# A change to a kernel

A Trainium2 kernel in Tile. Each change is traced through the code before it is run; then its result is given, and at the end why.

## The inputs

From the reference program:

~~~python
kernel_name = 'mk_sandwich_d4_jaxref_r8_0198a7'
~~~

The reference program's inputs, by name, type and shape:

~~~text
L0_attn_x: float32 [8, 256, 128]
L0_attn_w_q: float32 [128, 1024]
L0_attn_w_k: float32 [128, 1024]
L0_attn_w_v: float32 [128, 2048]
L0_attn_w_a: float32 [128, 16]
L0_attn_w_b: float32 [128, 16]
L0_attn_w_g: float32 [128, 2048]
L0_attn_w_out: float32 [2048, 128]
L0_attn_A_log: float32 [16]
L0_attn_dt_bias: float32 [16]
L0_attn_conv_q: float32 [1024, 4]
L0_attn_conv_k: float32 [1024, 4]
L0_attn_conv_v: float32 [2048, 4]
L0_attn_norm_w: float32 [128]
L0_ffn_wqkv: float32 [2, 128, 1536]
L0_ffn_q_scale: float32 [2, 64]
L0_ffn_k_scale: float32 [2, 64]
L0_ffn_wo: float32 [2, 512, 128]
L0_ffn_ln_g: float32 [2, 128]
L0_ffn_ln_b: float32 [2, 128]
L0_ffn_w1: float32 [2, 128, 682]
L0_ffn_b1: float32 [2, 682]
L0_ffn_w2: float32 [2, 341, 128]
L0_ffn_b2: float32 [2, 128]
L1_attn_W1_q: float32 [64, 256]
L1_attn_W2_q: float32 [64, 256]
L1_attn_W1_k: float32 [64, 128]
L1_attn_W2_k: float32 [64, 128]
L1_attn_Wv: float32 [128, 128]
L1_attn_bv: float32 [128]
L1_attn_Wo: float32 [128, 128]
L1_attn_bo: float32 [128]
L1_ffn_w1_w: float32 [512, 128]
L1_ffn_w1_s: float32 [512]
L1_ffn_w2_w: float32 [512, 128]
L1_ffn_w2_s: float32 [512]
L1_ffn_h1_w: float32 [512, 512]
L1_ffn_h1_s: float32 [512]
L1_ffn_h2_w: float32 [512, 512]
L1_ffn_h2_s: float32 [512]
L1_ffn_w3_w: float32 [128, 512]
L1_ffn_w3_s: float32 [128]
L2_attn_Wq: float32 [128, 1024]
L2_attn_Wk: float32 [128, 1024]
L2_attn_Wv: float32 [128, 1024]
L2_attn_Wo: float32 [1024, 128]
L2_ffn_gate_W: float32 [128, 8]
L2_ffn_gate_b: float32 [8]
L2_ffn_expert_W: float32 [8, 128, 128]
L2_ffn_expert_b: float32 [8, 128]
L3_attn_ln1_w: float32 [128]
L3_attn_ln1_b: float32 [128]
L3_attn_ln2_w: float32 [128]
L3_attn_ln2_b: float32 [128]
L3_attn_m1_W_in: float32 [512, 128]
L3_attn_m1_conv_w: float32 [256, 4]
L3_attn_m1_conv_b: float32 [256]
L3_attn_m1_W_xp: float32 [136, 256]
L3_attn_m1_W_dt: float32 [256, 8]
L3_attn_m1_dt_b: float32 [256]
L3_attn_m1_A_log: float32 [256, 64]
L3_attn_m1_D: float32 [256]
L3_attn_m1_W_out: float32 [128, 256]
L3_attn_m2_W_in: float32 [512, 128]
L3_attn_m2_conv_w: float32 [256, 4]
L3_attn_m2_conv_b: float32 [256]
L3_attn_m2_W_xp: float32 [136, 256]
L3_attn_m2_W_dt: float32 [256, 8]
L3_attn_m2_dt_b: float32 [256]
L3_attn_m2_A_log: float32 [256, 64]
L3_attn_m2_D: float32 [256]
L3_attn_m2_W_out: float32 [128, 256]
L3_ffn_w_gate: int32 [384, 128]
L3_ffn_w_up: int32 [384, 128]
L3_ffn_w_down: int32 [128, 384]
~~~

## The kernel

This version passes the check below. Parts that the changes do not touch are left out, as marked.

~~~python
from contextlib import ExitStack
import numpy as np
import concourse.bass as bass
import concourse.tile as tile
from concourse import mybir
F32 = mybir.dt.float32
BF16 = mybir.dt.bfloat16
I32 = mybir.dt.int32
AF = mybir.ActivationFunctionType
ALU = mybir.AluOpType
AX = mybir.AxisListType
PSUM = bass.MemoryType.PSUM
P = 128
NB = 8
L = 256
NT = NB * L // P
D = 128
EPS = 1e-5
NEG = -1e30
LEVELS = (1, 2, 4, 8, 16, 32)
LOG1P = (
    1.0, -0.49999892711639404, 0.33329710364341736, -0.24951615929603577,
# ... lines 23 to 27 left out
    row, col = i[:, None], i[None, :]
# ... lines 29 to 119 left out
class Ctx:
    def __init__(self, tc, I, es):
        self.tc, self.nc, self.I = tc, tc.nc, I
        self.const = es.enter_context(tc.tile_pool(name="const", bufs=1))
        self.small = es.enter_context(tc.tile_pool(name="small", bufs=4))
        self.turn = 0
    def load(self, name, shape, pool=None, ap=None, dtype=F32, bcast=False, eng=None):
        pool = pool or self.const
        t = pool.tile(shape, dtype, name="w_" + name)
        ap = self.I[name] if ap is None else ap
        if bcast:
            ap = ap.partition_broadcast(P)
        (eng or self.nc.sync).dma_start(out=t, in_=ap)
        return t
    def evac(self, out, in_, eng=None):
        if eng is None:
            self.turn ^= 1
            eng = "sv"[self.turn]
        if eng == "s":
            self.nc.scalar.copy(out, in_)
        else:
            self.nc.vector.tensor_copy(out, in_)
    def rsqrt(self, out, in_, bias, scale=1.0):
        self.nc.scalar.activation(out, in_, AF.Sqrt, bias=bias, scale=scale)
        self.nc.vector.reciprocal(out, out)
    def layernorm(self, dst, src, n):
        nc = self.nc
        st = self.small.tile([P, n, 6], F32, name="ln_st")
        mv = self.small.tile([P, n, 2], F32, name="ln_mv")
        rs = self.small.tile([P, n], F32, name="ln_rs")
        for i in range(n):
            nc.vector.bn_stats(out=st[:, i, :], in_=src[:, i, :])
            nc.vector.bn_aggr(out=mv[:, i, :], in_=st[:, i, :])
        self.rsqrt(rs, mv[:, :, 1], self.eps)
        for i in range(n):
            nc.vector.tensor_scalar(dst[:, i, :], src[:, i, :], mv[:, i, 0:1], rs[:, i:i + 1], ALU.subtract, ALU.mult)
    def add_normed(self, pool, y, i0, n):
        t = pool.tile([P, n, D], F32, name="yn")
        self.layernorm(t, y, n)
        xs = self.x[:, i0:i0 + n, :]
        self.nc.gpsimd.tensor_tensor(xs, xs, t, ALU.add)
    def normed_T(self, pool, psum, dst, off, keep=None, tag="a", xtag=None):
        nc = self.nc
        if off:
            nc.gpsimd.memset(dst[:, :, 0:off], 0.0)
        for g in range(NT // 4):
            xn = keep[:, 4 * g:4 * g + 4, :] if keep is not None else pool.tile([P, 4, D], F32, name="xn", tag=xtag or "xn")
            self.layernorm(xn, self.x[:, 4 * g:4 * g + 4, :], 4)
            self.transposed(psum, dst[:, 2 * g:2 * g + 2, off:off + L], xn, tag)
    def transposed(self, psum, dst, src, tag="a"):
        ps = psum.tile([P, 512], F32, name="ps_t", tag=tag)
        for j in range(4):
            self.nc.tensor.transpose(ps[:, j * P:(j + 1) * P], src[:, j, :], self.ident)
        self.evac(dst, ps.rearrange("p (b t) -> p b t", t=L))
    def softplus(self, pool, out, z, n, name):
        nc = self.nc
        u = pool.tile([P, n], F32, name=name + "_u")
        acc = pool.tile([P, n], F32, name=name + "_acc")
        nc.scalar.activation(u, z, AF.Abs)
        nc.scalar.activation(u, u, AF.Exp, scale=-1.0)
        nc.vector.tensor_scalar(acc, u, LOG1P[-1], None, ALU.mult)
        for c in LOG1P[-2::-1]:
            nc.vector.scalar_tensor_tensor(acc, acc, c, u, ALU.add, ALU.mult)
        nc.vector.scalar_tensor_tensor(out, z, 0.0, acc, ALU.max, ALU.add)
def over(ap, n, axis):
    a = ap.unsqueeze(axis)
    s = list(a.shape)
    s[axis] = n
    return a.to_broadcast(s)
def l0_attn(k):
    nc, I, x = k.nc, k.I, k.x
    R2, H4, C2 = range(2), range(4), range(2)
    HALF = (slice(0, 64), slice(64, 128))
    with ExitStack() as es:
        w = es.enter_context(k.tc.tile_pool(name="l0a_w", bufs=1))
        raw = es.enter_context(k.tc.tile_pool(name="l0a_raw", bufs=1))
        s1 = es.enter_context(k.tc.tile_pool(name="l0a_s1", bufs=1))
        s2 = es.enter_context(k.tc.tile_pool(name="l0a_s2", bufs=2))
        s3 = es.enter_context(k.tc.tile_pool(name="l0a_s3", bufs=3))
        psum = es.enter_context(k.tc.tile_pool(name="l0a_ps", bufs=2, space=PSUM))
        psum2 = es.enter_context(k.tc.tile_pool(name="l0a_ps2", bufs=3, space=PSUM))
        def pa():
            return psum.tile([P, 512], F32, name="ps_a", tag="a")
        def pb():
            return psum2.tile([P, 2, 512], F32, name="ps_b", tag="b")
        after = k.load("c_after", [P, P], w)
        causal, ident16 = w.tile([P, P], BF16, name="causal"), w.tile([P, P], BF16, name="ident16")
# ... lines 207 to 209 left out
        levels, ident64 = k.load("c_levels", [P, len(LEVELS), 64], w), k.load("c_ident64", [P, 64], w)
# ... lines 211 to 214 left out
        wk = [w.tile([P, 4, 2048], F32, name=f"wk{h}", tag="wk") for h in range(2)]
        wg = [w.tile([P, 1024], F32, name=f"wg{h}", tag="wg") for h in range(2)]
        wo = [w.tile([P, 8, D], F32, name=f"wo{h}", tag="wo") for h in range(2)]
        def weights(h):
            for j in range(4):
                sl = slice(j * 512, (j + 1) * 512)
                wr = raw.tile([P, 512], F32, name="wr")
                nc.sync.dma_start(out=wr, in_=I["l0a_w"][h, :, sl])
                for tap in range(4):
                    cv = raw.tile([P, 512], F32, name="cv", bufs=2)
                    nc.scalar.dma_start(out=cv, in_=I["l0a_conv"][h, tap, sl].partition_broadcast(P))
                    nc.vector.tensor_tensor(wk[h][:, tap, sl], wr, cv, ALU.mult)
            nc.sync.dma_start(out=wg[h], in_=I["l0a_wg"][:, h * 1024:(h + 1) * 1024])
            nc.sync.dma_start(out=wo[h], in_=I["l0a_wout"][8 * h:8 * h + 8].rearrange("h p d -> p h d"))
            nc.vector.tensor_scalar(wo[h], wo[h], norm_w, None, ALU.mult)
        xT = s1.tile([P, NB, 3 + L], F32, name="xT")
        k.normed_T(s2, psum, xT, 3, xtag="gU")
        weights(0)
        def gates(name):
            return s1.tile([P, NT, 16], F32, name=name)
        beta, g, eG, eGd = gates("beta"), gates("g"), gates("eG"), gates("eGd")
        ps = pa()
# ... lines 237 to 243 left out
        flat = "p i h -> p (i h)"
# ... lines 245 to 248 left out
        ps = pa()
# ... lines 250 to 256 left out
        ysb = s1.tile([P, NT, D], F32, name="ysb")
        Yfs = []
        for j in C2:
            t = s1.tile([P, 8, P], F32, name=f"Yf{j}")
            nc.gpsimd.memset(t[64:128, :, 0:64], 0.0)
            Yfs.append(t)
        def slots(ap):
            return ap.rearrange("p (r s) -> p s r", r=2)
        def pairs(ap):
            return ap.rearrange("p (s r) -> p s r", r=2)
        def prepare(h2, b, c, o):
            i, h0 = 2 * b + c, 8 * h2
            qk = s2.tile([P, 2, 8, 64], F32, name="qk")
            v = s3.tile([P, 8, P], F32, name="v")
# ... lines 271 to 280 left out
            var = s1.tile([P, 5, 8, 64], F32, name="var")
            sq = var[:, 0:2].rearrange("p a h d -> p (a h d)")
            nc.gpsimd.tensor_tensor(sq, qkf, qkf, ALU.mult)
            rr = s2.tile([P, 2, 8], F32, name="rr")
            nc.vector.tensor_reduce(rr, var[:, 0:2], AX.X, ALU.add)
            k.rsqrt(rr, rr, k.eps6)
            cf = s2.tile([P, 5, 8], F32, name="cf")
# ... lines 288 to 300 left out
            if c == 0:
                o["kd"] = s2.tile([P, 8, 64], F32, name="kd")
# ... lines 303 to 305 left out
            T = s2.tile([P, 4, 3, P], F32, name="T")
            todo = [(T[:, p, n, :], n, p) for n in range(3) for p in H4]
            dsts = [T[:, :, n, :] for n in range(3)]
            if c:
                o["T2"] = T2 = s1.tile([P, 4, 2, P], F32, name="T2")
# ... lines 311 to 316 left out
            E = s1.tile([P, 8, P], F32, name="E")
            pe = pb()
            for r in R2:
                gh = g[:, i, h0 + 4 * r:h0 + 4 * r + 4]
                gU = s2.tile([P, 4, P], F32, name="gU")
# ... lines 322 to 340 left out
            o["M"] = M = s2.tile([P, 8, P], F32, name="M")
            o["Q"] = Q = s2.tile([P, 8, P], F32, name="Q")
# ... lines 343 to 346 left out
        def blocks(ps, at, lhs, rhs):
            for first in R2:
                for p in H4:
                    for hf in R2:
                        r = first ^ hf
                        nc.tensor.matmul(
                            ps[HALF[hf], r, at + p * 64:at + (p + 1) * 64], lhs[HALF[hf], 4 * r + p, :], rhs(HALF[hf], 4 * r + p),
                            start=True, stop=True,
                        )
        def inverses(os, Yf):
            XY, Z = {}, {}
            for n in range(len(LEVELS)):
                last = n == len(LEVELS) - 1
                for c in C2:
                    Ps = s2.tile([P, 8, 64], F32, name="Ps")
                    nc.gpsimd.tensor_tensor(Ps, os[c]["M"][:, :, 0:64], over(levels[:, n, :], 8, 1), ALU.mult)
                    ps = pb()
                    if n == 0:
                        t = XY[c] = s3.tile([P, 2, 8, 64], F32, name="XY")
# ... lines 366 to 368 left out
                    else:
                        X = XY[c][:, 0]
                        blocks(ps, 0, Ps, lambda rows, h: X[rows, h, :])
                        Z[c] = s2.tile([P, 8, 64], F32, name="Z")
# ... lines 373 to 375 left out
                for c in C2:
                    X, Y = XY[c][:, 0], XY[c][:, 1]
# ... lines 378 to 392 left out
            for c in C2:
# ... lines 394 to 396 left out
                Z[c] = s2.tile([P, 8, 64], F32, name="Z")
# ... lines 398 to 403 left out
        def outputs(h2, b, c, o, Yf, S):
# ... lines 405 to 407 left out
            if c:
                ps = pb()
                for p in H4:
                    for r in R2:
                        nc.tensor.matmul(ps[:, r, p * P:(p + 1) * P], o["T2"][HALF[r], p, 1, :], S[HALF[r], p, :], start=True, stop=True)
                nc.vector.tensor_tensor(v, ps.rearrange(heads, t=P), v, ALU.add)
            ps = pb()
            for h in range(8):
                nc.tensor.matmul(ps[:, h // 4, (h % 4) * P:(h % 4 + 1) * P], Yf[:, h, :], v[:, h, :], start=True, stop=True)
            dl = s2.tile([P, 8, P], F32, name="dl")
            nc.scalar.copy(dl.rearrange("p h t -> p (h t)"), ps.rearrange("p r c -> p (r c)"))
            if c == 0:
                ps = pa()
                for p in H4:
                    for r in R2:
                        nc.tensor.matmul(ps[HALF[r], p * P:(p + 1) * P], o["kd"][:, 2 * p + r, :], dl[:, 4 * r + p, :], start=True, stop=True)
                k.evac(S.rearrange("p h t -> p (h t)"), ps)
            po = pb()
            for h in range(8):
                r, p = divmod(h, 4)
                nc.tensor.matmul(po[:, r, p * P:(p + 1) * P], Q[:, h, :], dl[:, h, :], start=True, stop=c == 0)
                if c:
                    nc.tensor.matmul(po[:, r, p * P:(p + 1) * P], o["T2"][HALF[r], p, 0, :], S[HALF[r], p, :], start=False, stop=True)
            pg = pb()
            for r in R2:
                nc.tensor.matmul(pg[:, r, :], xT[:, b, 3 + c * P:3 + (c + 1) * P], wg[h2][:, r * 512:(r + 1) * 512], start=True, stop=True)
            gate = s2.tile([P, 8, P], F32, name="gate")
            nc.scalar.activation(gate.rearrange("p h t -> p (h t)"), pg.rearrange("p r c -> p (r c)"), AF.Silu)
            osq = s1.tile([P, 8, P], F32, name="osq", tag="E")
            nc.scalar.activation(osq.rearrange("p h t -> p (h t)"), po.rearrange("p r c -> p (r c)"), AF.Square)
            rs = s2.tile([P, 8], F32, name="rs")
# ... lines 439 to 443 left out
            yT = s2.tile([P, 8, P], F32, name="yT", tag="dl")
            for r in R2:
                ps = pa()
                for p in H4:
                    nc.tensor.transpose(ps[:, p * P:(p + 1) * P], gate[:, 4 * r + p, :], k.ident)
                k.evac(yT[:, 4 * r:4 * r + 4, :].rearrange("p h t -> p (h t)"), ps)
            ps = pa()
            for h in range(8):
                nc.tensor.matmul(ps[:, 0:D], yT[:, h, :], wo[h2][:, h, :], start=h == 0, stop=h == 7)
            if h2 == 0:
                k.evac(ysb[:, i, :], ps[:, 0:D])
            else:
                nc.vector.tensor_tensor(ysb[:, i, :], ps[:, 0:D], ysb[:, i, :], ALU.add)
        for h2 in range(2):
            if h2:
                weights(1)
            for b in range(NB):
                os = [{}, {}]
                S = s2.tile([P, 4, P], F32, name="S")
# ... lines 463 to 469 left out
def load_l0_ffn(k, pool):
# ... lines 471 to 476 left out
    for l in range(2):
        w = {}
        for n, shape in (("wqkv", [P, 1536]), ("wo", [P, 4, D]), ("w1", [P, 768]), ("w2", [P, 3, D])):
            w[n] = pool.tile(shape, F32, name=f"w_l0f_{n}{l}")
            k.nc.sync.dma_start(out=w[n], in_=k.I["l0f_" + n][l])
        w["qs"] = pool.tile([P, 2, 64], F32, name=f"w_l0f_qs{l}")
        k.nc.scalar.dma_start(out=w["qs"], in_=k.I["l0f_qs"][l].partition_broadcast(P))
        k.l0f.append(w)
def l0_ffn(k):
    nc, I = k.nc, k.I
    with ExitStack() as es:
        s1 = es.enter_context(k.tc.tile_pool(name="l0f_s1", bufs=1))
        s2 = es.enter_context(k.tc.tile_pool(name="l0f_s2", bufs=2))
        psum = es.enter_context(k.tc.tile_pool(name="l0f_ps", bufs=4, space=PSUM))
        psum2 = es.enter_context(k.tc.tile_pool(name="l0f_ps2", bufs=2, space=PSUM))
        def pa():
            return psum.tile([P, 512], F32, name="ps_a", tag="a")
        def pb():
            return psum2.tile([P, 1024], F32, name="ps_b", tag="b")
        y = s1.tile([P, NT, D], F32, name="y")
        for gq in range(4):
            k.layernorm(y[:, 4 * gq:4 * gq + 4], k.x[:, 4 * gq:4 * gq + 4], 4)
        hT = s1.tile([P, NB, L + 1], F32, name="hT")
        nc.gpsimd.memset(hT[64:128, :, 0:1], 0.0)
        tabs = []
        for l in range(2):
            tb, qs = s1.tile([P, 2, 2, 2, 64], F32, name=f"tab{l}"), k.l0f[l]["qs"]
# ... lines 504 to 507 left out
        def attention(l, b):
            w, tb = k.l0f[l], tabs[l]
            V = s2.tile([P, 2, 512], F32, name="V")
            T = s2.tile([P, 2, 4, 2, P], F32, name="T", tag="T")
            for c in range(2):
                lhsT = hT[:, b, c * P:(c + 1) * P]
                qk = s2.tile([P, 2, 8, 64], F32, name="qk")
                for j in range(3):
                    ps = pa()
                    nc.tensor.matmul(ps, lhsT, w["wqkv"][:, j * 512:(j + 1) * 512], start=True, stop=True)
                    k.evac(qk[:, j].rearrange("p h d -> p (h d)") if j < 2 else V[:, c, :], ps)
                sq = s2.tile([P, 2, 8, 64], F32, name="sq", tag="sq")
                nc.gpsimd.tensor_tensor(sq, qk, qk, ALU.mult)
                rn = s2.tile([P, 2, 8], F32, name="rn")
                nc.vector.tensor_reduce(rn, sq, AX.X, ALU.add)
# ... lines 523 to 528 left out
                t2 = s2.tile([P, 2, 8, 64], F32, name="t2", tag="sq")
                for d, e in ((0, 32), (32, 0)):
                    nc.gpsimd.tensor_tensor(t2[:, :, :, d:d + 32], qk[:, :, :, e:e + 32], over(tb[:, c, 1, :, d:d + 32], 8, 2), ALU.mult)
                nc.vector.tensor_tensor(qk, qk, over(tb[:, c, 0], 8, 2), ALU.mult)
                nc.vector.tensor_tensor(qk, qk, t2, ALU.add)
                for n in range(2):
                    ps = pa()
                    for hp in range(4):
                        nc.tensor.transpose(ps[:, hp * P:(hp + 1) * P], qk[:, n, 2 * hp:2 * hp + 2, :], k.ident)
                    k.evac(T[:, n, :, c, :], ps.rearrange("p (h t) -> p h t", t=P))
            for c in range(2):
                nk, nh = (c + 1) * P, 8 // (c + 1)
                sums = s2.tile([P, 8], F32, name="sums")
                po = pa()
                for u in range(c + 1):
                    ps = pb()
                    hps = range(u * nh // 2, (u + 1) * nh // 2)
                    heads = [2 * hp + r for r in range(2) for hp in hps]
                    for i, h in enumerate(heads):
                        rows = slice(64 * (h % 2), 64 * (h % 2) + 64)
                        nc.tensor.matmul(ps[:, i * nk:(i + 1) * nk], T[rows, 0, h // 2, c, :], T[rows, 1, h // 2, 0:c + 1, :], start=True, stop=True)
                    s = s2.tile([P, nh, nk], F32, name="s", tag="s")
                    nc.vector.tensor_tensor(s, ps.rearrange("p (h t) -> p h t", t=nk), over(k.band[:, L - nk:L], nh, 1), ALU.add)
                    mx = s2.tile([P, nh], F32, name="mx", tag="mx")
                    nc.vector.tensor_reduce(mx, s, AX.X, ALU.max, negate=True)
                    for i, h in enumerate(heads):
                        nc.scalar.activation(s[:, i, :], s[:, i, :], AF.Exp, bias=mx[:, i:i + 1], accum_out=sums[:, h:h + 1])
                    pT = s2.tile([P, nh * (c + 1), P], F32, name="pT", tag="pT")
                    sb = s.rearrange("p h (k t) -> p (h k) t", t=P)
                    for q in range(2):
                        ps = pa()
                        for j in range(4):
                            nc.tensor.transpose(ps[:, j * P:(j + 1) * P], sb[:, 4 * q + j, :], k.ident)
                        k.evac(pT[:, 4 * q:4 * q + 4, :].rearrange("p h t -> p (h t)"), ps)
                    for i, h in enumerate(heads):
                        for kb in range(c + 1):
                            nc.tensor.matmul(po[:, h * 64:(h + 1) * 64], pT[:, i * (c + 1) + kb, :], V[:, kb, h * 64:(h + 1) * 64], start=kb == 0, stop=kb == c)
                nc.vector.reciprocal(sums, sums)
                o = s2.tile([P, 8, 64], F32, name="o", tag="o")
                nc.vector.tensor_tensor(o, po.rearrange("p (h d) -> p h d", d=64), over(sums, 64, 2), ALU.mult)
                ps = pa()
                for j in range(4):
                    nc.tensor.transpose(ps[:, j * P:(j + 1) * P], o[:, 2 * j:2 * j + 2, :], k.ident)
                oT = s2.tile([P, 4, P], F32, name="oT", tag="oT")
                k.evac(oT.rearrange("p h t -> p (h t)"), ps)
# ... lines 574 to 578 left out
        def feed_forward(l, b0):
            w = k.l0f[l]
            ps = pa()
            for j in range(4):
                i, o = 2 * b0 + j, slice(j * 64, (j + 1) * 64)
                nc.tensor.matmul(ps[:, o], k.shift, y[:, i, 64:128], start=True, stop=j % 2 == 0)
                if j % 2:
                    nc.tensor.matmul(ps[:, o], k.carry, y[:, i - 1, 64:128], start=False, stop=True)
            h = s2.tile([P, 4, D], F32, name="h", tag="o")
            nc.gpsimd.tensor_copy(h[:, :, 0:64], y[:, 2 * b0:2 * b0 + 4, 0:64])
            k.evac(h[:, :, 64:128], ps[:, 0:256].rearrange("p (i d) -> p i d", d=64))
            k.layernorm(h, h, 4)
            ps = pa()
            for j in range(4):
                nc.tensor.transpose(ps[:, j * P:(j + 1) * P], h[:, j, :], k.ident)
            hn = s2.tile([P, 512], F32, name="hn", tag="oT")
            nc.vector.tensor_scalar(hn, ps, k.l0f_lng[:, l:l + 1], k.l0f_lnb[:, l:l + 1], ALU.mult, ALU.add)
            hh = s2.tile([P, 3, 512], F32, name="hh", tag="T")
            for j in range(3):
# ... lines 598 to 600 left out
                gl = s2.tile([P, 512], F32, name="gl")
# ... lines 602 to 604 left out
            for t in range(4):
                o = slice(t * D, (t + 1) * D)
                nc.tensor.matmul(ps[:, o], k.ones[0:1, :], k.l0f_b2[:, l, :], start=True, stop=False)
                for j in range(3):
# ... lines 609 to 611 left out
        for l in range(2):
            for b0 in range(0, NB, 2):
                ps = pa()
                for j in range(4):
                    nc.tensor.transpose(ps[:, j * P:(j + 1) * P], y[:, 2 * b0 + j, :], k.ident)
                ps3 = ps.rearrange("p (b t) -> p b t", t=L)
                k.evac(hT[0:64, b0:b0 + 2, 0:L], ps3[0:64])
# ... lines 619 to 624 left out
def load_l1_attn(k, pool):
    k.l1a_w, k.l1a_wp = k.load("l1a_w", [P, 384], pool), k.load("l1a_wp", [P, P], pool)
    k.l1a_wo, k.l1a_b = k.load("l1a_wo", [P, P], pool), k.load("l1a_b", [1, 2, D], pool)
    k.plucker = k.load("c_plucker", [P, 16, 6], pool)
def l1_attn(k):
    nc = k.nc
    with ExitStack() as es:
        s1 = es.enter_context(k.tc.tile_pool(name="l1a_s1", bufs=1))
        s2 = es.enter_context(k.tc.tile_pool(name="l1a_s2", bufs=2))
        psum = es.enter_context(k.tc.tile_pool(name="l1a_ps", bufs=4, space=PSUM))
        psum4 = es.enter_context(k.tc.tile_pool(name="l1a_ps4", bufs=1, space=PSUM))
        def pa():
            return psum.tile([P, 512], F32, name="ps_a", tag="a")
        xT = s1.tile([P, NB, 1 + L], F32, name="xT")
        k.normed_T(s2, psum, xT, 1)
        lps, vas = [], []
        for j in range(2):
            lp = s1.tile([P, 32, 32], F32, name=f"lp{j}")
            nc.gpsimd.memset(lp, 0.0)
            va = s1.tile([P, 2, 16, 9], F32, name=f"va{j}")
            nc.gpsimd.memset(va, 1.0)
            lps.append(lp)
            vas.append(va)
        for b in range(NB):
            T = s2.tile([P, 2, 4, 2, P], F32, name="T")
            va = vas[b % 2]
            for c in range(2):
# ... lines 652 to 655 left out
                pp = s2.tile([P, 2, 2, 64], F32, name="pp")
# ... lines 657 to 659 left out
                prod = s2.tile([P, 32, 4, 4], F32, name="prod")
                nc.vector.tensor_tensor(prod, over(pq[:, 0], 4, 3), over(pq[:, 1], 4, 2), ALU.mult)
                ln = s2.tile([P, 32, 6], F32, name="ln")
                for o, i in ((0, 0), (3, 1), (5, 2)):
                    nc.vector.tensor_tensor(ln[:, :, o:o + 3 - i], prod[:, :, i, i + 1:4], prod[:, :, i + 1:4, i], ALU.subtract)
                sq = s2.tile([P, 32, 6], F32, name="sq")
                nc.gpsimd.tensor_tensor(sq, ln, ln, ALU.mult)
                rn = s2.tile([P, 32], F32, name="rn")
                nc.vector.tensor_reduce(rn, sq, AX.X, ALU.add)
# ... lines 669 to 672 left out
                kl, kp, kr = ln[:, 16:32], lp[:, 16:32, 0:6], rn[:, 16:32]
                nc.gpsimd.tensor_tensor(kl, kl, k.plucker, ALU.mult)
                ends = "p h (a b) -> p h a b"
                nc.vector.tensor_tensor(
# ... lines 677 to 680 left out
                for n in range(2):
                    ps = pa()
                    for g in range(4):
                        nc.tensor.transpose(ps[:, g * P:(g + 1) * P], lp[:, 16 * n + 4 * g:16 * n + 4 * g + 4, :], k.ident)
                    k.evac(T[:, n, :, c, :], ps.rearrange("p (g t) -> p g t", t=P))
            p0 = s2.tile([P, 4, 4, L], F32, name="p0")
            p1 = s2.tile([P, 4, 4, P], F32, name="p1")
            for kc, g0, ng in ((0, 0, 2), (0, 2, 2), (1, 0, 4)):
                nq = L if kc == 0 else P
                ps = psum4.tile([P, 4, 512], F32, name="ps_s")
                for g in range(ng):
                    for r in range(4):
                        rows = slice(32 * r, 32 * r + 6)
                        nc.tensor.matmul(ps[:, r, g * nq:(g + 1) * nq], T[rows, 1, g0 + g, kc, :], T[rows, 0, g0 + g, kc:2, :], start=True, stop=True)
                dst = p1 if kc else p0[:, :, g0:g0 + 2, :]
                nc.scalar.activation(dst, ps.rearrange("p r (g t) -> p r g t", t=nq), AF.Exp)
            for pm in (p0[:, :, :, 0:P], p1):
                for r in range(4):
                    nc.gpsimd.tensor_tensor(pm[:, r], pm[:, r], over(k.upto, 4, 1), ALU.mult)
            y = s2.tile([P, 2, D], F32, name="y")
            for c in range(2):
                ps = pa()
                for h in range(16):
                    o = slice(9 * h, 9 * h + 9)
                    nc.tensor.matmul(ps[:, o], p0[:, h % 4, h // 4, c * P:(c + 1) * P], va[:, 0, h, :], start=True, stop=c == 0)
                    if c:
                        nc.tensor.matmul(ps[:, o], p1[:, h % 4, h // 4, :], va[:, 1, h, :], start=False, stop=True)
                ph = ps[:, 0:144].rearrange("p (h d) -> p h d", d=9)
                ri = s2.tile([P, 16], F32, name="ri")
                nc.vector.reciprocal(ri, ph[:, :, 8])
                o = s2.tile([P, 16, 8], F32, name="o")
                nc.vector.tensor_tensor(o, ph[:, :, 0:8], over(ri, 8, 2), ALU.mult)
                ps = pa()
                nc.tensor.transpose(ps[:, 0:P], o.rearrange("p h d -> p (h d)"), k.ident)
                oT = s2.tile([P, P], F32, name="oT")
                k.evac(oT, ps[:, 0:P])
# ... lines 717 to 721 left out
def load_l1_ffn(k, pool):
    k.l1f_w12, k.l1f_h = k.load("l1f_w12", [P, 2, 512], pool), k.load("l1f_h", [P, 2, 4, 512], pool)
    k.l1f_w3, k.l1f_s = k.load("l1f_w3", [P, 4, D], pool), k.load("l1f_s", [P, 4, 4], pool)
    k.l1f_s3 = k.load("l1f_s3", [P, D], pool, bcast=True)
def l1_ffn(k):
    nc = k.nc
    with ExitStack() as es:
        s1 = es.enter_context(k.tc.tile_pool(name="l1f_s1", bufs=1))
        s2 = es.enter_context(k.tc.tile_pool(name="l1f_s2", bufs=2))
        psum = es.enter_context(k.tc.tile_pool(name="l1f_ps", bufs=8, space=PSUM))
        def pa():
            return psum.tile([P, 512], F32, name="ps_a", tag="a")
        xT = s1.tile([P, NB, L], F32, name="xT")
        k.normed_T(s2, psum, xT, 0)
        s = k.l1f_s
        for blk in range(4):
            rhs = xT[:, 2 * blk:2 * blk + 2, :]
            h = s2.tile([P, 4, 512], F32, name="h0")
            for oc in range(4):
                p1, p2 = pa(), pa()
                o = slice(oc * P, (oc + 1) * P)
                nc.tensor.matmul(p1, k.l1f_w12[:, 0, o], rhs, start=True, stop=True)
                nc.tensor.matmul(p2, k.l1f_w12[:, 1, o], rhs, start=True, stop=True)
                sl = s2.tile([P, 512], F32, name="sl")
                nc.scalar.activation(sl, p1, AF.Silu, scale=s[:, 0, oc:oc + 1])
                nc.vector.scalar_tensor_tensor(h[:, oc, :], p2, s[:, 1, oc:oc + 1], sl, ALU.mult, ALU.mult)
            for n in range(2):
                hn = s2.tile([P, 4, 512], F32, name=f"h{n + 1}")
                for oc in range(4):
                    ps = pa()
                    for kc in range(4):
                        nc.tensor.matmul(ps, k.l1f_h[:, n, kc, oc * P:(oc + 1) * P], h[:, kc, :], start=kc == 0, stop=kc == 3)
                    nc.scalar.activation(hn[:, oc, :], ps, AF.Gelu, scale=s[:, 2 + n, oc:oc + 1])
                h = hn
            ps = pa()
# ... lines 757 to 759 left out
            y = s2.tile([P, 4, D], F32, name="y")
            nc.vector.tensor_tensor(y, ps.rearrange("p (i d) -> p i d", d=D), over(k.l1f_s3, 4, 1), ALU.mult)
            k.add_normed(s2, y, 4 * blk, 4)
def load_l2_attn(k, pool):
    k.l2a_w, k.l2a_wo = k.load("l2a_w", [P, 3, 1024], pool), k.load("l2a_wo", [P, 8, D], pool)
def l2_attn(k):
    nc = k.nc
    with ExitStack() as es:
        s1 = es.enter_context(k.tc.tile_pool(name="l2a_s1", bufs=1))
        s2 = es.enter_context(k.tc.tile_pool(name="l2a_s2", bufs=2))
        psum = es.enter_context(k.tc.tile_pool(name="l2a_ps", bufs=4, space=PSUM))
        psum2 = es.enter_context(k.tc.tile_pool(name="l2a_ps2", bufs=2, space=PSUM))
        def pa():
            return psum.tile([P, 512], F32, name="ps_a", tag="a")
        xT = s1.tile([P, NB, L], F32, name="xT")
        k.normed_T(s2, psum, xT, 0)
        for b in range(NB):
            T = s2.tile([P, 8, 2, L], F32, name="T", bufs=1)
# ... lines 778 to 782 left out
            V = s2.tile([P, 2, 1024], F32, name="V")
# ... lines 784 to 788 left out
            oT = s2.tile([P, 8, L], F32, name="oT")
            for u in range(4):
                heads = [4 * u + 2 * hl + r for r in range(2) for hl in range(2)]
                s = s2.tile([P, 2, 4, L], F32, name="s")
                m = s2.tile([P, 8, 4], F32, name="m")
                for c in range(2):
                    ps = psum2.tile([P, 1024], F32, name="ps_b", tag="b")
                    for i, h in enumerate(heads):
                        rows = slice(64 * (h % 2), 64 * (h % 2) + 64)
                        nc.tensor.matmul(ps[:, i * L:(i + 1) * L], T[rows, h // 2, 0, c * P:(c + 1) * P], T[rows, h // 2, 1, :], start=True, stop=True)
                    mc = m[:, 4 * c:4 * c + 4, :]
                    ps3 = ps.rearrange("p (n t) -> p n t", t=64)
# ... lines 801 to 803 left out
                    nc.vector.tensor_tensor(s[:, c].rearrange("p h (j t) -> p (h j) t", t=64), ps3, over(mc.rearrange("p h j -> p (h j)"), 64, 2), ALU.subtract)
                    nc.scalar.activation(s[:, c], s[:, c], AF.Exp, scale=0.125)
                sj = s.rearrange("p c h (j t) -> p (c h j) t", t=64)
                l = s2.tile([P, 8, 4], F32, name="l")
                nc.vector.tensor_reduce(l.rearrange("p h j -> p (h j)"), sj, AX.X, ALU.add)
                a = s2.tile([P, 8, 3], F32, name="a")
                nc.vector.tensor_tensor(a, m[:, :, 0:3], m[:, :, 1:4], ALU.subtract)
                nc.scalar.activation(a, a, AF.Exp, scale=0.125)
                t = s2.tile([P, 8], F32, name="t")
                for j in range(1, 4):
                    nc.vector.tensor_tensor(t, a[:, :, j - 1], l[:, :, j - 1], ALU.mult)
                    nc.vector.tensor_tensor(l[:, :, j], t, l[:, :, j], ALU.add)
                wt = s2.tile([P, 8, 4], F32, name="wt")
                nc.vector.reciprocal(wt, l)
                nc.vector.tensor_tensor(a, a, wt[:, :, 0:3], ALU.mult)
                for j in (2, 1, 0):
                    nc.vector.tensor_tensor(wt[:, :, j], wt[:, :, j + 1], a[:, :, j], ALU.mult)
                nc.gpsimd.tensor_tensor(sj, sj, over(wt.rearrange("p h j -> p (h j)"), 64, 2), ALU.mult)
                pT = s2.tile([P, 4, 2, 2, P], F32, name="pT")
                for i in range(4):
                    ps = pa()
                    for kb in range(2):
                        for c in range(2):
                            o = (2 * kb + c) * P
                            nc.tensor.transpose(ps[:, o:o + P], s[:, c, i, kb * P:(kb + 1) * P], k.ident)
                    k.evac(pT[:, i].rearrange("p k c t -> p (k c t)"), ps)
                ps = pa()
                for i, h in enumerate(heads):
                    rows, o = slice(64 * (h % 2), 64 * (h % 2) + 64), (i % 2) * L
                    for kb in range(2):
                        nc.tensor.matmul(ps[rows, o:o + L], V[:, kb, h * 64:(h + 1) * 64], pT[:, i, kb, :, :], start=kb == 0, stop=kb == 1)
                k.evac(oT[:, 2 * u:2 * u + 2, :].rearrange("p h t -> p (h t)"), ps)
            ps = pa()
# ... lines 837 to 839 left out
            y = s2.tile([P, 2, D], F32, name="y")
            k.evac(y.rearrange("p i d -> p (i d)"), ps[:, 0:256])
            k.add_normed(s2, y, 2 * b, 2)
def load_l2_ffn(k, pool):
    k.l2f_gw, k.l2f_gb = k.load("l2f_gw", [P, 8], pool), k.load("l2f_gb", [P, 8], pool, bcast=True)
    k.l2f_w, k.l2f_b = k.load("l2f_w", [P, 8, D], pool), k.load("l2f_b", [1, 8 * D], pool)
    k.rank = k.load("c_rank", [P, NT, 8], pool)
def l2_ffn(k):
    nc = k.nc
    with ExitStack() as es:
        s1 = es.enter_context(k.tc.tile_pool(name="l2f_s1", bufs=1))
        s2 = es.enter_context(k.tc.tile_pool(name="l2f_s2", bufs=2))
        psum = es.enter_context(k.tc.tile_pool(name="l2f_ps", bufs=4, space=PSUM))
        psum2 = es.enter_context(k.tc.tile_pool(name="l2f_ps2", bufs=2, space=PSUM))
        xT = s1.tile([P, NB, L], F32, name="xT")
        k.normed_T(s2, psum, xT, 0)
        def lhsT(i):
            return xT[:, i // 2, (i % 2) * P:(i % 2 + 1) * P]
        def routing(name):
            return s1.tile([P, NT, 8], F32, name=name)
        ps = psum.tile([P, 512], F32, name="ps_g", tag="a")
# ... lines 861 to 863 left out
        best = s1.tile([P, NT], F32, name="best")
# ... lines 865 to 868 left out
        v.tensor_tensor(p, p, over(best, 8, 2), ALU.subtract)
        nc.scalar.activation(p, p, AF.Exp)
        v.tensor_reduce(best, p, AX.X, ALU.add)
        v.reciprocal(best, best)
        v.tensor_tensor(p, p, over(best, 8, 2), ALU.mult)
        def first_of_best(mask, of):
            v.tensor_reduce(best, of, AX.X, ALU.max)
            v.tensor_tensor(e, of, over(best, 8, 2), ALU.is_equal)
            v.tensor_tensor(e, e, k.rank, ALU.mult)
            v.tensor_reduce(best, e, AX.X, ALU.max)
            v.tensor_tensor(mask, e, over(best, 8, 2), ALU.is_equal)
# ... lines 880 to 889 left out
        for b in range(NB):
            y = s2.tile([P, 2, D], F32, name="y")
            for c in range(2):
                i = 2 * b + c
                ps = psum2.tile([P, 1024], F32, name="ps_e", tag="b")
                for j in range(2):
                    o = slice(512 * j, 512 * j + 512)
                    nc.tensor.matmul(ps[:, o], lhsT(i), wf[:, o], start=True, stop=False)
                    nc.tensor.matmul(ps[:, o], k.ones[0:1, :], k.l2f_b[:, o], start=False, stop=True)
                ye = s2.tile([P, 8, D], F32, name="ye")
# ... lines 900 to 902 left out
def load_l3_attn(k, pool):
    k.flip = k.load("c_flip", [P, P], pool)
    k.l3a_ln = k.load("l3a_ln", [P, 4, D], pool, bcast=True)
    k.l3a = []
    for m in ("m1", "m2"):
        shapes = {"win": [P, 512], "wxp": [P, 2, 136], "wdt": [9, 256], "wout": [P, 2, D], "alog": [P, 2, 64], "cols": [P, 2, 3]}
        w = {n: k.load(f"l3a_{m}_{n}", s, pool) for n, s in shapes.items()}
        k.l3a.append(w)
def l3_attn(k):
    nc = k.nc
    U = 2 * L
    with ExitStack() as es:
        s1 = es.enter_context(k.tc.tile_pool(name="l3a_s1", bufs=1))
        s2 = es.enter_context(k.tc.tile_pool(name="l3a_s2", bufs=2))
        s3 = es.enter_context(k.tc.tile_pool(name="l3a_s3", bufs=3))
        s4 = es.enter_context(k.tc.tile_pool(name="l3a_s4", bufs=4))
        dram = es.enter_context(k.tc.tile_pool(name="l3a_d", bufs=2, space=bass.MemoryType.DRAM))
        psum = es.enter_context(k.tc.tile_pool(name="l3a_ps", bufs=2, space=PSUM))
        psumd = es.enter_context(k.tc.tile_pool(name="l3a_psd", bufs=2, space=PSUM))
        psumy = es.enter_context(k.tc.tile_pool(name="l3a_psy", bufs=1, space=PSUM))
        def pa():
            return psum.tile([P, 512], F32, name="ps_a", tag="a")
        for m, w in enumerate(k.l3a):
            w["wk"] = s1.tile([P, 4, 256], F32, name="wk", bufs=2)
            cv = k.load(f"l3a_m{m + 1}_conv", [P, 4, 256], s2, bcast=True)
            nc.vector.tensor_tensor(w["wk"], cv, over(w["win"][:, 0:256], 4, 1), ALU.mult)
            w["A"] = s1.tile([P, 2, 64], F32, name="A", bufs=2)
            nc.scalar.activation(w["A"], w["alog"], AF.Exp)
            nc.vector.tensor_scalar(w["A"], w["A"], 1e-20, -1.0, ALU.max, ALU.mult)
        xTs, los = [], []
        for j in range(2):
            t = s1.tile([P, 2, 3 + L], F32, name=f"xT{j}")
            nc.gpsimd.memset(t[:, :, 0:3], 0.0)
            xTs.append(t)
            t = s1.tile([9, U], F32, name=f"lo{j}")
            nc.gpsimd.memset(t, 1.0)
            los.append(t)
        xns, x1s = {}, {}
        def prologue(u, o):
            g, m = divmod(u, 2)
            w = k.l3a[m]
            if m == 0:
                xs = xns[g] = s2.tile([P, 4, D], F32, name="xn")
                k.layernorm(xs, k.x[:, 4 * g:4 * g + 4, :], 4)
                yield
                k.layernorm(xs, xs, 4)
                nc.gpsimd.tensor_tensor(xs, xs, over(k.l3a_ln[:, 0, :], 4, 1), ALU.mult)
                nc.gpsimd.tensor_tensor(xs, xs, over(k.l3a_ln[:, 1, :], 4, 1), ALU.add)
                yield
            xT, lo = xTs[u % 2], los[u % 2]
            ps = pa()
            for j in range(4):
                d = slice(j * P, (j + 1) * P)
                if m == 0:
                    nc.tensor.transpose(ps[:, d], xns[g][:, j, :], k.ident)
                else:
                    nc.tensor.matmul(ps[:, d], xns[g][:, j ^ 1, :], k.flip, start=True, stop=True)
            nc.vector.tensor_copy(xT[:, :, 3:3 + L], ps.rearrange("p (b t) -> p b t", t=L))
            yield
            xc, sz = s2.tile([P, 2, U], F32, name="xc"), s2.tile([P, 2, U], F32, name="sz")
            for ec in range(2):
                ps = pa()
                for tap in range(4):
                    nc.tensor.matmul(ps, w["wk"][:, tap, ec * P:(ec + 1) * P], xT[:, :, tap:tap + L], start=tap == 0, stop=tap == 3)
                nc.scalar.activation(xc[:, ec, :], ps, AF.Silu, bias=w["cols"][:, ec, 0:1])
            for ec in range(2):
                ps = pa()
                nc.tensor.matmul(ps, w["win"][:, 256 + ec * P:256 + (ec + 1) * P], xT[:, :, 3:3 + L], start=True, stop=True)
                nc.scalar.activation(sz[:, ec, :], ps, AF.Silu)
            yield
            ps = pa()
            for ec in range(2):
                nc.tensor.matmul(ps, w["wxp"][:, ec, 8:136], xc[:, ec, :], start=ec == 0, stop=ec == 1)
            BC = s2.tile([P, U], F32, name="BC")
            nc.scalar.copy(BC, ps)
            bc = dram.tile([P, U], F32, name="bc")
            nc.sync.dma_start(out=bc, in_=BC)
            pl = pa()
            for ec in range(2):
                nc.tensor.matmul(pl[0:8, :], w["wxp"][:, ec, 0:8], xc[:, ec, :], start=ec == 0, stop=ec == 1)
            nc.scalar.copy(lo[0:8, :], pl[0:8, :])
            yield
            un, zr = s2.tile([P, 2, U], F32, name="sp_u"), s2.tile([P, 2, U], F32, name="sp_z")
            for ec in range(2):
                ps = pa()
                nc.tensor.matmul(ps, w["wdt"][:, ec * P:(ec + 1) * P], lo, start=True, stop=True)
                nc.scalar.activation(un[:, ec, :], ps, AF.Abs)
                nc.vector.tensor_scalar(zr[:, ec, :], ps, 0.0, None, ALU.max)
            nc.scalar.activation(un, un, AF.Exp, scale=-1.0)
            yield
            dt = s2.tile([P, 2, U], F32, name="dt")
            nc.vector.tensor_scalar(dt, un, LOG1P[-1], None, ALU.mult)
            for n, c in enumerate(LOG1P[-2::-1]):
                nc.vector.scalar_tensor_tensor(dt, dt, c, un, ALU.add, ALU.mult)
                if n % 2:
                    yield
            nc.vector.tensor_tensor(dt, dt, zr, ALU.add)
            dtx = s2.tile([P, 2, U], F32, name="dtx")
            nc.gpsimd.tensor_tensor(dtx, dt, xc, ALU.mult)
            nc.vector.memset(dt.rearrange("p e (b t) -> p e b t", t=L)[:, :, :, 0:1], 1e23)
            o.update(xc=xc, sz=sz, bc=bc.rearrange("(a n) t -> n a t", a=2), dt=dt, dtx=dtx)
            yield
        def epilogue(u, o):
            g, m = divmod(u, 2)
            w, py = k.l3a[m], o["py"]
            t = s2.tile([P, 2, U], F32, name="t", tag="sp_u")
            for ec in range(2):
                nc.vector.scalar_tensor_tensor(t[:, ec, :], o["xc"][:, ec, :], w["cols"][:, ec, 2:3], py[:, ec, :], ALU.mult, ALU.add)
            nc.gpsimd.tensor_tensor(t, o["sz"], t, ALU.mult)
            yield
            ps = pa()
            for j in range(4):
                for ec in range(2):
                    nc.tensor.matmul(ps[:, j * D:(j + 1) * D], t[:, ec, j * P:(j + 1) * P], w["wout"][:, ec, :], start=ec == 0, stop=ec == 1)
            xs = s2.tile([P, 4, D], F32, name=f"x1{m}")
            nc.scalar.copy(xs.rearrange("p i d -> p (i d)"), ps)
            yield
            if m == 0:
                x1s[g] = xs
                return
            ps = pa()
            for j in range(4):
                nc.tensor.matmul(ps[:, j * D:(j + 1) * D], k.flip, xs[:, j ^ 1, :], start=True, stop=True)
            xs = x1s[g]
            nc.vector.tensor_tensor(xs, ps.rearrange("p (i d) -> p i d", d=D), xs, ALU.add)
            yield
            k.layernorm(xs, xs, 4)
            nc.gpsimd.tensor_tensor(xs, xs, over(k.l3a_ln[:, 2, :], 4, 1), ALU.mult)
            nc.gpsimd.tensor_tensor(xs, xs, over(k.l3a_ln[:, 3, :], 4, 1), ALU.add)
            nc.gpsimd.tensor_tensor(xs, xs, xns[g], ALU.add)
            yield
            k.add_normed(s2, xs, 4 * g, 4)
        units = 8
        made = [{} for _ in range(units)]
        for _ in prologue(0, made[0]):
            pass
        behind = iter(())
        for u in range(units):
            o, w = made[u], k.l3a[u % 2]
            ahead = prologue(u + 1, made[u + 1]) if u + 1 < units else iter(())
            o["py"] = psumy.tile([P, 2, U], F32, name="ps_y")
            for n in range(64):
                BCs = s4.tile([P, 2, U], F32, name="BCs")
                nc.sync.dma_start(out=BCs, in_=o["bc"][n].partition_broadcast(P))
                h = psumd.tile([P, 2, U], F32, name="ps_h")
                for ec in range(2):
                    nc.scalar.activation(h[:, ec, :], o["dt"][:, ec, :], AF.Exp, scale=w["A"][:, ec, n:n + 1])
                db = s3.tile([P, 2, U], F32, name="db")
                nc.gpsimd.tensor_tensor(db, o["dtx"], over(BCs[:, 0, :], 2, 1), ALU.mult)
                flat = h.rearrange("p e t -> p (e t)")
                nc.vector.tensor_tensor_scan(flat, flat, db.rearrange("p e t -> p (e t)"), 0.0, ALU.mult, ALU.add)
                hc = s3.tile([P, 2, U], F32, name="hc")
                nc.vector.tensor_tensor(hc, h, over(BCs[:, 1, :], 2, 1), ALU.mult)
                for ec in range(2):
                    nc.tensor.matmul(o["py"][:, ec, :], k.ident, hc[:, ec, :], start=n == 0, stop=n == 63)
                if n % 2:
                    next(behind, None)
                if n % 3 == 2:
                    next(ahead, None)
            for _ in ahead:
                pass
            for _ in behind:
                pass
            behind = epilogue(u, o)
        for _ in behind:
            pass
def load_l3_ffn(k, pool):
    wi, di = k.load("l3f_w", [P, 2, 384], pool, dtype=I32), k.load("l3f_wd", [P, 3, D], pool, dtype=I32)
    k.l3f_w = pool.tile([P, 2, 384], F32, name="l3f_wf")
    k.l3f_wd = pool.tile([P, 3, D], F32, name="l3f_wdf")
    for f, i in ((k.l3f_w, wi), (k.l3f_wd, di)):
        k.nc.vector.tensor_scalar(f, i, 1.0 / 127.0, None, ALU.mult)
def l3_ffn(k):
    nc = k.nc
    with ExitStack() as es:
        s1 = es.enter_context(k.tc.tile_pool(name="l3f_s1", bufs=1))
        s2 = es.enter_context(k.tc.tile_pool(name="l3f_s2", bufs=2))
        psum = es.enter_context(k.tc.tile_pool(name="l3f_ps", bufs=8, space=PSUM))
        def pa():
            return psum.tile([P, 512], F32, name="ps_a", tag="a")
        xT = s1.tile([P, NB, L], F32, name="xT")
        k.normed_T(s2, psum, xT, 0)
        for blk in range(4):
            rhs = xT[:, 2 * blk:2 * blk + 2, :]
            h = s2.tile([P, 3, 512], F32, name="h")
            for oc in range(3):
                pg, pu = pa(), pa()
                o = slice(oc * P, (oc + 1) * P)
                nc.tensor.matmul(pg, k.l3f_w[:, 0, o], rhs, start=True, stop=True)
                nc.tensor.matmul(pu, k.l3f_w[:, 1, o], rhs, start=True, stop=True)
                sl = s2.tile([P, 512], F32, name="sl")
# ... lines 1094 to 1099 left out
            y = s2.tile([P, 4, D], F32, name="y")
            k.evac(y.rearrange("p i d -> p (i d)"), ps)
            k.add_normed(s2, y, 4 * blk, 4)
LAYERS = [
# ... lines 1104 to 1112 left out
def program(tc, I, out, layers):
    nc = tc.nc
    with ExitStack() as es:
        k = Ctx(tc, I, es)
        k.x = k.const.tile([P, NT, D], F32, name="x")
        nc.sync.dma_start(out=k.x, in_=I["x"].rearrange("i p d -> p i d"))
        for n in ("ident", "ones", "upto"):
            setattr(k, n, k.load("c_" + n, [P, P]))
        k.eps = k.const.tile([P, 1], F32, name="eps")
        nc.vector.memset(k.eps, EPS)
        k.eps6 = k.const.tile([P, 1], F32, name="eps6")
        nc.vector.memset(k.eps6, 1e-6)
        layers = list(layers)
        while layers and layers[0][0] is None:
            layers.pop(0)[1](k)
        pools = []
        for n, _ in enumerate(layers):
            m = len(layers) - 1 - n
            cm = tc.tile_pool(name=f"w{m}", bufs=1)
            pools.append((cm, cm.__enter__()))
        for (load, _), (_, pool) in zip(layers, pools[::-1]):
            load(k, pool)
        for _, layer in layers:
            layer(k)
            pools.pop()[0].__exit__(None, None, None)
        nc.sync.dma_start(out=out.rearrange("i p d -> p i d"), in_=k.x)
def kernel(**inputs):
    import concourse.bacc as bacc
    from concourse.bass_utils import run_bass_kernel_spmd
    arrays = {n: np.asarray(a) for n, a in inputs.items()}
    feeds = laid_out(arrays) | {"c_" + n: a for n, a in shape_constants().items()}
    nc = bacc.Bacc("TRN2", target_bir_lowering=False, num_devices=1)
    aps = {
        n: nc.dram_tensor(f"in_{n}", a.shape, mybir.dt.from_np(a.dtype), kind="ExternalInput").ap()
        for n, a in feeds.items()
    }
    out = nc.dram_tensor("out_0", (NT, P, D), F32, kind="ExternalOutput").ap()
    with tile.TileContext(nc) as tc:
        program(tc, aps, out, LAYERS)
    r = run_bass_kernel_spmd(nc, [{f"in_{n}": a for n, a in feeds.items()}], core_ids=[0])
    return r.results[0]["out_0"].reshape(NB, L, D)
~~~

## The check

Each version is built for the chip and then run in the instruction-level simulator with its race detector on. The run must end, and the outputs must be finite and agree with the reference within bounds. A version can fail by a data race, a semaphore race, a deadlock, NaN or inf, wrong values, a read of memory that it has not written, or a refusal by the build. The simulator fills memory that was never written with NaN and refuses most reads of bytes that still belong to an earlier tile. Tile gives a tile its slot at its first write; tiles of one tag take their slots in the order in which the code first writes them, while other ready work may be reordered; a deadlock over slots is found when the kernel is built. The race detector takes semaphore waits and drains, with what follows from them, as order. Queue order serves between TensorE's matmuls and transposes, except in the row-tile case below; on another engine it does not order a compute instruction's write after an earlier compute instruction's read, whatever the distance. It also counts as data races, when nothing orders them, two engines on one PSUM bank and 32-partition quadrant, reads included; two matmuls from different row tiles of one tiling mode into one bank and quadrant; and two Pool instructions in which different Q7 cores both read or both write the same 16 partitions, the cores being counted from each operand's start partition. A wait on an engine's compute instruction covers its earlier compute instructions. Most reads of SBUF or PSUM bytes last written under another tensor's name are refused, padding included.

## Change 1, to the kernel above

~~~diff
--- before.py
+++ after.py
@@ -938,6 +938,10 @@
             nc.gpsimd.memset(t, 1.0)
             los.append(t)
         xns, x1s = {}, {}
+        HALF = (slice(0, 64), slice(64, 128))
+        ident64 = k.load("c_ident64", [P, 64], s1)
+        def turns(t):
+            return t.rearrange("p (b j t) -> p j b t", b=2, t=64)
         def prologue(u, o):
             g, m = divmod(u, 2)
             w = k.l3a[m]
@@ -972,11 +976,17 @@
             yield
             ps = pa()
             for ec in range(2):
-                nc.tensor.matmul(ps, w["wxp"][:, ec, 8:136], xc[:, ec, :], start=ec == 0, stop=ec == 1)
-            BC = s2.tile([P, U], F32, name="BC")
-            nc.scalar.copy(BC, ps)
-            bc = dram.tile([P, U], F32, name="bc")
-            nc.sync.dma_start(out=bc, in_=BC)
+                nc.tensor.matmul(ps, w["wxp"][:, ec, 8:136], turns(xc[:, ec, :]), start=ec == 0, stop=ec == 1)
+            BC = s2.tile([P, 4, 2, 64], F32, name="BC")
+            nc.scalar.copy(BC.rearrange("p j b t -> p (j b t)"), ps)
+            cd = dram.tile([64, U], F32, name="cd")
+            for b in range(2):
+                nc.sync.dma_start(out=cd[:, b * L:(b + 1) * L], in_=BC[64:128, :, b, :])
+            ps = pa()
+            for j in range(4):
+                nc.tensor.transpose(ps[:, j * 64:(j + 1) * 64], BC[0:64, j].rearrange("p b t -> p (b t)"), k.ident[0:64, 0:64])
+            B = s2.tile([P, 4, 64], F32, name="B")
+            nc.scalar.copy(B.rearrange("p j n -> p (j n)"), ps[:, 0:256])
             pl = pa()
             for ec in range(2):
                 nc.tensor.matmul(pl[0:8, :], w["wxp"][:, ec, 0:8], xc[:, ec, :], start=ec == 0, stop=ec == 1)
@@ -997,10 +1007,18 @@
                 if n % 2:
                     yield
             nc.vector.tensor_tensor(dt, dt, zr, ALU.add)
-            dtx = s2.tile([P, 2, U], F32, name="dtx")
-            nc.gpsimd.tensor_tensor(dtx, dt, xc, ALU.mult)
+            dtx = s2.tile([P, 2, 4, 2, 64], F32, name="dtx")
+            for ec in range(2):
+                nc.gpsimd.tensor_tensor(dtx[:, ec], turns(dt[:, ec, :]), turns(xc[:, ec, :]), ALU.mult)
             nc.vector.memset(dt.rearrange("p e (b t) -> p e b t", t=L)[:, :, :, 0:1], 1e23)
-            o.update(xc=xc, sz=sz, bc=bc.rearrange("(a n) t -> n a t", a=2), dt=dt, dtx=dtx)
+            yield
+            dtxT = s2.tile([P, 4, 2, P], F32, name="dtxT")
+            for j in range(2):
+                ps = pa()
+                for n in range(4):
+                    nc.tensor.transpose(ps[:, n * P:(n + 1) * P], dtx[:, n % 2, 2 * j + n // 2].rearrange("p b t -> p (b t)"), k.ident)
+                nc.scalar.copy(dtxT[:, 2 * j:2 * j + 2].rearrange("p j e c -> p (j e c)"), ps)
+            o.update(xc=xc, sz=sz, cd=cd, dt=dt, dtxT=dtxT, B=B)
             yield
         def epilogue(u, o):
             g, m = divmod(u, 2)
@@ -1041,20 +1059,38 @@
             o, w = made[u], k.l3a[u % 2]
             ahead = prologue(u + 1, made[u + 1]) if u + 1 < units else iter(())
             o["py"] = psumy.tile([P, 2, U], F32, name="ps_y")
+            diags = {}
+            def diag(n):
+                t = s3.tile([P, 2, 4, 64], F32, name="dB")
+                bn = o["B"].rearrange("p j n -> p n j")[:, n:n + 2, :]
+                nc.gpsimd.tensor_tensor(t, over(over(ident64, 4, 1), 2, 1), over(bn, 64, 3), ALU.mult)
+                diags[n], diags[n + 1] = t[:, 0], t[:, 1]
+            def inputs(n):
+                ps = psumd.tile([P, 2, 2, L], F32, name="ps_h")
+                d = diags.pop(n)
+                for j in range(4):
+                    for ec in range(2):
+                        for b in range(2):
+                            nc.tensor.matmul(ps[:, b, ec, j * 64:(j + 1) * 64], o["dtxT"][HALF[b], j, ec, :], d[HALF[b], j, :], start=True, stop=True)
+                return ps
+            diag(0)
             for n in range(64):
-                BCs = s4.tile([P, 2, U], F32, name="BCs")
-                nc.sync.dma_start(out=BCs, in_=o["bc"][n].partition_broadcast(P))
-                h = psumd.tile([P, 2, U], F32, name="ps_h")
+                if n % 2 == 0 and n < 62:
+                    diag(n + 2)
+                Cs = s4.tile([P, U], F32, name="Cs")
+                nc.sync.dma_start(out=Cs, in_=o["cd"][n].partition_broadcast(P))
+                dA = s3.tile([P, 2, 2, L], F32, name="dA")
                 for ec in range(2):
-                    nc.scalar.activation(h[:, ec, :], o["dt"][:, ec, :], AF.Exp, scale=w["A"][:, ec, n:n + 1])
-                db = s3.tile([P, 2, U], F32, name="db")
-                nc.gpsimd.tensor_tensor(db, o["dtx"], over(BCs[:, 0, :], 2, 1), ALU.mult)
-                flat = h.rearrange("p e t -> p (e t)")
-                nc.vector.tensor_tensor_scan(flat, flat, db.rearrange("p e t -> p (e t)"), 0.0, ALU.mult, ALU.add)
-                hc = s3.tile([P, 2, U], F32, name="hc")
-                nc.vector.tensor_tensor(hc, h, over(BCs[:, 1, :], 2, 1), ALU.mult)
+                    nc.scalar.activation(dA[:, :, ec, :], o["dt"][:, ec, :].rearrange("p (b t) -> p b t", t=L), AF.Exp, scale=w["A"][:, ec, n:n + 1])
+                db = inputs(n)
+                on_v = n % 5 == 4
+                h = db if on_v else s3.tile([P, 2, 2, L], F32, name="h")
+                flat = "p b e t -> p (b e t)"
+                nc.vector.tensor_tensor_scan(h.rearrange(flat), dA.rearrange(flat), db.rearrange(flat), 0.0, ALU.mult, ALU.add)
+                hc = s3.tile([P, 2, 2, L], F32, name="hc")
+                (nc.vector if on_v else nc.gpsimd).tensor_tensor(hc, h, over(Cs.rearrange("p (b t) -> p b t", t=L), 2, 2), ALU.mult)
                 for ec in range(2):
-                    nc.tensor.matmul(o["py"][:, ec, :], k.ident, hc[:, ec, :], start=n == 0, stop=n == 63)
+                    nc.tensor.matmul(o["py"][:, ec, :], k.ident, hc[:, :, ec, :], start=n == 0, stop=n == 63)
                 if n % 2:
                     next(behind, None)
                 if n % 3 == 2:
~~~

### Trace

1. The hunks, all in `l3_attn`.
- Hunk 1: adds `HALF`, `ident64` ([128, 64] in `s1`, name `w_c_ident64`) and the view `turns`, which orders tokens as (j, b, t64).
- Hunk 2: the `wxp` matmul streams `turns(xc)`. `BC` becomes [128, 4, 2, 64]. The DRAM tile `cd` is [64, 512], written by two DMAs. Four transposes go into a `pa()` tile, then a copy into `B` [128, 4, 64].
- Hunk 3: `dtx` becomes [128, 2, 4, 2, 64]. One more `yield`. Eight transposes fill `dtxT` [128, 4, 2, 128].
- Hunk 4: adds `diag` (GpSimd, tag `dB`, 3 slots) and `inputs` (16 matmuls into `ps_h`, 2 banks, 2 slots). `Cs` replaces `BCs`, `dA` moves to SBUF, `h` is PSUM or `s3`, and `hc` runs on VectorE or GpSimd.

2. Is the layout of C right? A column of `xc[:, ec, :]` is b·256 + j·64 + t. After `turns`, the `ps` column is j·128 + b·64 + t, which is `BC[p, j, b, t]`. The old view "(a n) t -> n a t" put B on rows 0:64 and C on rows 64:128. `cd[:, b*L:(b+1)*L]` takes `BC[64:128, :, b, :]`: 64 × 4 × 64 elements in order (j, t), which is token j·64 + t. The sides are [64, 256] and [64, 4, 64], equal in count, with runs of 256 B. Both DMAs precede the first `o["cd"][n]` read on the same tile, and n = 0..63 covers its rows. `Cs` is (b, token).

3. Is B written before it is read, and with what? The transpose of `BC[0:64, j]` ([64, 128], contiguous) with `k.ident[0:64, 0:64]` gives [128, 64] at columns j·64. All four start at partition 0, so they use one row tile. Columns 0:256 are written, and `ps[:, 0:256]` is all that the copy reads. So `B[b·64+t, j, n]` is B[n] at token j·64 + t of batch b.

4. `dtxT`. `dtx[:, ec]` is (j, b, t), matching both `turns` inputs. It is computed before the memset of `dt`; that write-after-read is on one tile, so Tile places a wait. For loop j = 1 and n = 0..3 the sources are (ec 0, j 2), (ec 1, j 2), (ec 0, j 3), (ec 1, j 3). The destination `dtxT[:, 2:4]` flattened as "(j e c)" has the same order. Hence `dtxT[b·64+t, j, ec, c]` is dtx of channel c.

5. The product. `over(over(ident64, 4, 1), 2, 1)` and `over(bn, 64, 3)` are both [128, 2, 4, 64], with three free dims and SBUF operands, which is legal on GpSimd. `d[b·64+t, j, t']` = ident64[b·64+t, t'] · B. The matmul contracts over t and gives dtx[c, j·64+t'] · B[n] at `ps[c, b, ec, j·64+t']`. This needs `c_ident64` to be two stacked 64×64 identities; `shape_constants` is left out.

6. Do row tiles meet in one bank? `ps_h` is [128, 2, 2, 256] fp32, 4 KiB per partition. Index b steps 512 fp32, so b = 0 is the first bank and b = 1 the second. Row tile 0 (`HALF[0]`) writes only b = 0, and row tile 64 writes only b = 1. Within one bank all eight matmuls share a row tile, so queue order serves. Each output is 64 columns with `start=True, stop=True`. The Trainium skill, page "PSUM — Partial Sum Buffer", states that a first matmul clears bits and not data, so earlier columns survive. The eight (j, ec) pairs fill all 512 columns of each bank. On slot reuse at n + 2, the new tile waits for the release after its last reader: the scan, or for n = 4, 9, …, 59 the VectorE multiply. The `py` group stays open in its own two banks.

7. PSUM total: `pa` 2 × 1, `psumd` 2 × 2, `psumy` 1 × 2, which makes 8 banks as before.

8. Engine legality in the loop. For n = 0..3 the scan writes SBUF `h`, reads SBUF `dA` and reads PSUM `db`: one PSUM input. GpSimd then reads `h` and `Cs`, both SBUF. For n = 4, 9, …, 59, `h = db`, the scan works in place in PSUM with the same pattern on input and output, and `on_v` sends the multiply to VectorE with one PSUM input. GpSimd never receives a PSUM operand. ScalarE no longer touches `ps_h`. The operands start at partition 0 on all new GpSimd instructions, so each Q7 core keeps its 16 partitions. The moving operand `hc[:, :, ec, :]` is 2 × 256 = 512 columns in (b, t) order, matching `py[:, ec, :]`.

9. Scan resets. The flat order is (b, e, t), with segments starting at 0, 256, 512 and 768. The memset sets `dt` to 1e23 at t = 0 of every (e, b). `A` ≤ −1e-20, so the exponent is ≤ −1000 and `dA` is 0 at those four places. No state leaks across segments.

10. Slots of `dB`. `diag(0)` takes slot 1 and n = 0 calls `diag(2)` (slot 2). At n = 2, `diag(4)` takes slot 3, while tile 0 was last read at n = 1. At n = 60, `diag(62)` serves n = 62 and 63, and n = 62 makes no call. At most two tiles are live in code order, against three slots. Every `pop(n)` finds its key. `h`, `hc`, `dA` and `Cs` die within their trip.

11. Slots across units. The m = 0 prologue now has 12 or more yields, depending on the length of `LOG1P` (partly left out). `ahead` gets 21 calls and is then drained. `B` and `dtxT` for u + 1 are written during loop u; the tile of u − 1 was released at the end of loop u − 1, so two slots suffice. For `xc`, unit u + 1 writes at the third or fourth `next(ahead)`, n ≥ 8, and the epilogue of u − 1 read `xc` at n = 1. The new `pa()` tiles are each evacuated before the next yield. `py` of unit u waits for the epilogue read emitted at n = 1, and `hc` for n = 0 and 1 holds 2 of 3 slots until then. That read sits on VectorE behind scans 0 and 1 in code order. Scan 1 needs `inputs(1)`, which is written after the blocked `py` matmul of n = 0. The matmul waits for its slot while other ready work may be reordered, so TensorE can issue `inputs(1)` first; VectorE can also take the epilogue read early. No cycle is forced.

12. SBUF growth per partition. Added: `B` 2 KiB, `dtxT` 8, `dB` 6, `dA` 12, `h` 12, `Cs` 8, `ident64` 0.25, total 48.25. Removed: `BCs` 16 and `db` 12. Net +20.25 KiB.
- `s1`: `wk` 8, `A` 1, `xT` 4.1, `lo` 4, `ident64` 0.25, about 17.4.
- `s2`, one slot each: conv 4, `xn` 2, `xc` 4, `sz` 4, `BC` 2, `B` 1, `sp_u` 4, `sp_z` 4, `dt` 4, `dtx` 4, `dtxT` 4, `x10` 2, `x11` 2, `yn` 2, which is 43; two slots make 86.
- `s3`: (2 + 4 + 4 + 4) × 3 = 42. `s4`: 8.
- l3a weights: 0.5 + 2 + 2 × 5.6 ≈ 13.7. l3f weights 9, constants about 10, `small` about 1.
- Sum about 187 KiB, against about 208 usable by the Trainium skill, page "SBUF — State Buffer". Earlier layers' weight pools are closed by then.

13. Weighing. No fault was found in indices, slots, space or operands. The riskiest new access is the pair of row-tile matmuls in `inputs`, closed by the layout `[P, 2, 2, L]` with `ps[:, b, ...]`, one bank per row tile. Remaining risks are the single `py` slot of step 11 and the unseen `c_ident64`. The version is expected to pass.

Verdict before the run: it passes the check (chance of passing: 77 in 100).

### Result

The version passed the check.

## Why change 1 passed

A near version failed with a data race:

~~~text
PsumBankConflict: PSUM bank conflict (core 0): PE WRITE(ps_h_27406) and the earlier PE WRITE(ps_h_27406) both use PSUM bank 3, partitions 0-31, and nothing orders them: the earlier instruction is PE instruction #16696 and engine PE is only synchronized with PE instructions through #16690. PSUM collision: two Tensor Engine matmuls from different row tiles (stationary operands at SBUF partitions 64 and 0, tiling mode 64x128) write the same PSUM bank quadrant (partitions 0-127 and 0-127) without ordering. The PE array runs different row tiles of one tiling mode concurrently; on trn2 this is NRT error 1004 (PSUM_COLLISION) at 4 or more fp32 columns per matmul and silently wrong sums at 1-2 colum [cut]
~~~

From that version to this one (the hunks that bear on the fault; 4 others are left out):

~~~diff
--- before.py
+++ after.py
@@ -941,4 +941,6 @@
         HALF = (slice(0, 64), slice(64, 128))
         ident64 = k.load("c_ident64", [P, 64], s1)
+        def turns(t):
+            return t.rearrange("p (b j t) -> p j b t", b=2, t=64)
         def prologue(u, o):
             g, m = divmod(u, 2)
@@ -1064,12 +1067,10 @@
                 diags[n], diags[n + 1] = t[:, 0], t[:, 1]
             def inputs(n):
-                ps = psumd.tile([P, 2, U], F32, name="ps_h")
+                ps = psumd.tile([P, 2, 2, L], F32, name="ps_h")
                 d = diags.pop(n)
                 for j in range(4):
-                    for first in range(2):
-                        for hf in range(2):
-                            ec, rows = first ^ hf, HALF[hf]
-                            c = j * P + hf * 64
-                            nc.tensor.matmul(ps[:, ec, c:c + 64], o["dtxT"][rows, j, ec, :], d[rows, j, :], start=True, stop=True)
+                    for ec in range(2):
+                        for b in range(2):
+                            nc.tensor.matmul(ps[:, b, ec, j * 64:(j + 1) * 64], o["dtxT"][HALF[b], j, ec, :], d[HALF[b], j, :], start=True, stop=True)
                 return ps
             diag(0)
~~~

The place most exposed is `inputs`, where matmuls from two row tiles (`HALF[0]` and `HALF[1]`, 64 rows each) write one PSUM tile on all 128 partitions. The rule stands in the check and in the Trainium skill, page "PSUM — Partial Sum Buffer": different row tiles of one tiling mode may not write one bank and quadrant at the same time, and software has to keep them apart. Queue order does not cover this pair.

Here the tile is `psumd.tile([P, 2, 2, L], F32, name="ps_h")` and the output is `ps[:, b, ec, j * 64:(j + 1) * 64]` with operands from `HALF[b]`. Index b steps 512 fp32, one 2 KiB bank, so each row tile owns a bank. `turns` makes this possible by placing the batch on the partition halves of `dtxT` and `B`.

The near version wrote `ps[:, ec, c:c + 64]` with `ec, rows = first ^ hf, HALF[hf]`. The bank followed `ec`, so for j = 0 the bank of ec = 1 received row tile 64 and then, as the next matmul, row tile 0. The message reports two unordered writes to `ps_h_27406`, bank 3, from stationary partitions 64 and 0; this is likely that pair. The skill page lists such a collision as measured on trn2. This version on a chip: not run.

The trace in hindsight. Step 6 decided it: b selects the bank, so each row tile keeps its own. Step 11 says the m = 0 prologue has "12 or more yields"; the code prints eight fixed `yield` points plus one for each odd n of the `LOG1P` loop, at least one with the four printed terms, so the printed lines support 9 or more. Step 11 is wrong that `xc` of unit u + 1 is written at the third or fourth `next(ahead)`, n ≥ 8: it is the fourth call (n = 11) for m = 0 and the second call (n = 5) for m = 1, which still follows the epilogue's read at n = 1. Step 12 counts the conv tile once, but `load` names it `w_l3a_m1_conv` and `w_l3a_m2_conv`; counted as two tags, like `x10` and `x11`, `s2` takes 94 KiB and the sum is about 195 KiB, still under 208. Step 5 rested on the left-out `shape_constants` for `c_ident64`; step 12 took constants as a guess; step 11 relied on Tile's reordering around the single `py` slot. The pass settles all three for the build and the simulator: values agree, the space fits, and no slot deadlock was found.

To carry over. When a change adds matmuls whose operands start at different SBUF row tiles, list the PSUM bank of each output by hand and check that no bank and quadrant receives two row tiles of one tiling mode without a wait or an explicit drain; alternating the banks between neighbouring matmuls does not give that order.
